# A change to a kernel

A Trainium2 kernel in raw Bass. Each change is traced through the code before it is run; then its result is given, and at the end why.

## The inputs

From the reference program:

~~~python
kernel_name = 'mk_xattn_ffn_d1_seqx_r8_18c863'
~~~

The reference program's inputs, by name, type and shape:

~~~text
x: float32 [8, 128, 512]
ctx_4096: float32 [8, 128, 512]
mask_1x1xSxS2_bk0: bool [1, 1, 128, 128]
L0_xattn_Wq: float32 [512, 4096]
L0_xattn_Wk: float32 [512, 1024]
L0_xattn_Wv: float32 [512, 1024]
L0_xattn_Wo: float32 [4096, 512]
L0_ffn_w1: float32 [1376, 512]
L0_ffn_w2: float32 [1376, 512]
L0_ffn_w3: float32 [512, 1376]
~~~

## The kernel

This version passes the check below. Parts that the changes do not touch are left out, as marked.

~~~python
import numpy as np
import concourse.bass as bass
import concourse.mybir as mybir
B, S, D = 8, 128, 512
TOK = B * S
KT = D // 128
NKV, G, DH = 8, 4, 128
NQ = NKV * G
HID = 1376
HT = -(-HID // 128)
HLAST = HID - 128 * (HT - 1)
BLK = 64
NFW = 11 * D
CH = 22 * BLK
# ... lines 15 to 32 left out
def build(nc, x_d, ctx_t, wk_d, wv_d, wq_d, wo_d, nf_d, nat_d, mask_t, table_d, out_d):
# ... lines 34 to 38 left out
    with ctx:
# ... lines 40 to 65 left out
        rows = sb("rows", [128, 2, 128])
# ... lines 67 to 126 left out
        dq12 = nc.dram_tensor("dq12_scratch", (128, 2 * NFW), f32, kind="Internal").ap()
        dq3 = nc.dram_tensor("dq3_scratch", (128, NFW), f32, kind="Internal").ap()
        tops_d = nc.dram_tensor("tops_scratch", (8, 4 * CH // BLK // 2, 128), f32, kind="Internal").ap()
        tops3_d = nc.dram_tensor("tops3_scratch", (2, 4, 4 * CH // 128, 128), f32, kind="Internal").ap()
        prjs = ctx.enter_context(nc.psum_tensor("prjs", [128, 2, 512], f32))
        bank = [ctx.enter_context(nc.psum_tensor(f"bank{i}", [128, 512], f32)) for i in range(2)]
        four = ctx.enter_context(nc.psum_tensor("four", [128, 4, 512], f32))
# ... lines 134 to 143 left out
        k_in = [sem("k_in0"), sem("k_in1")]
# ... lines 145 to 151 left out
        swapped = [sem("swapped0"), sem("swapped1")]
        vproj_done, v_copied = sem("vproj_done"), sem("v_copied")
        logits_done, tanh_done, exp_done, weights_done = (sem("logits_done"), sem("tanh_done"), sem("exp_done"),
                                                          sem("weights_done"))
        av_done, recip_done, an_done = sem("av_done"), sem("recip_done"), sem("an_done")
        at_done, at_hi, at_lo = sem("at_done"), sem("at_hi"), sem("at_lo")
        out_done, y_done = sem("out_done"), sem("y_done")
        wt_hi, wt_lo = sem("wt_hi"), sem("wt_lo")
        nat_in, nf_turned, rows_done, rows_out, scale_in = (sem("nat_in"), sem("nf_turned"), sem("rows_done"),
                                                            sem("rows_out"), sem("scale_in"))
        gate_done, silu_done, h_done, h_hi, h_lo = (sem("gate_done"), sem("silu_done"), sem("h_done"), sem("h_hi"),
                                                    sem("h_lo"))
        mask_step, key_swapped = sem("mask_step"), sem("key_swapped")
        down_done, final_done, stored = sem("down_done"), sem("final_done"), sem("stored")
        block = ctx.enter_context(nc.Block())
        def wait(eng, what, value):
            if not isinstance(value, int) or value > 0:
                eng.wait_ge(what, value)
        NSTEP = NKV * B
        NUNIT = NKV * 2 * G
        AHEAD = 8
        def unit_parts(u):
            return u // 8, u % 8 // 4, u % 4
        NK = 16
        WQ0, WO0 = 24, 28
        FIRST_POOL = (6, *range(8, 13), 14, *range(16, 21), 22, 24, 26)
        NF_BUF = [nfa, nfv, nfx]
        def nf_bufs(c):
            if c == 0:
                return nfv, nfa
            if c > NKV:
                return [(nfw, nfa), (nfv, nfy), (nfa, nfv)][c - NKV - 1]
            return NF_BUF[(2 * c - 4) % 3], NF_BUF[(2 * c - 3) % 3]
        def nf_stored(c):
            return 16 * (c + 1)
        SCALES = [(1, 0), (0, 0), (1, 1)] + ([x for c in range(2, 9) for x in ((1, c), (0, c - 1))]
                                            + [(0, 8), (1, 9), (1, 10), (0, 9), (1, 11), (0, 10), (0, 11)])
        def scale_value(which, c):
            upto = SCALES[:SCALES.index((which, c)) + 1]
# ... lines 191 to 197 stand in the diff
        def split(eng, n):
            if n <= WO0:
                early_pool = len([m for m in range(n) if m in FIRST_POOL])
                wait(eng, piece_lo, early_pool)
                wait(eng, piece_lo_dve, n - early_pool)
            else:
                eng.wait_ge(piece_lo, n - WO0 + len(FIRST_POOL))
        def source(n):
            if 4 <= n < 12:
                return early[:, n - 4, :], early_in[n - 4], 16
            return stage[:, n % 4, :], piece_in[n % 4], 16 * (1 if n < 4 else n // 4 - 1)
        def parts(n):
            if 1 <= n <= 4 or 12 <= n < 16:
                k, half = (n - 1, 0) if n <= 4 else (n - 12, 1)
                return cth[:, k, half * 512:half * 512 + 512], ctl[:, k, half * 512:half * 512 + 512]
            if n < 12:
                kv = max(0, n - 4)
                return wch[kv // 4][:, kv % 4, :], wcl[kv // 4][:, kv % 4, :]
            k = n % 4
            if n < WQ0:
                return wch[n // 4 - 4][:, k, :], wcl[n // 4 - 4][:, k, :]
            return wqh[:, k, :, :].rearrange("p k n -> p (k n)"), wql[:, k, :, :].rearrange("p k n -> p (k n)")
        STAGED = 20
        UNITS = [(0, 0), (1, 0), (0, 1), (1, 1)] + [(t, half) for t in range(2, HT) for half in range(2)]
        def units_of(t):
            return UNITS.index((t, 1)) + 1
        def nf_values(v):
            return range(15 * (v - 3) // 11, 15 * (v - 2) // 11) if 3 <= v < 14 else range(0)
        def first_query(v):
# ... lines 227 to 233 stand in the diff
        def nf_items(slot):
            return STREAM[nf_before(slot):nf_before(slot + 1)] if slot >= 0 else []
        def nf_adds(slot):
            return [(c, i) for c, i in nf_items(slot) if i is not None]
        def nf_tops(slot):
            return [c for c, i in nf_items(slot) if i is None]
        def nf_norms(slot):
            return [c + 1 for c, i in nf_items(slot) if i == 9 and c not in (8, 11)]
        def nf_finished(slot):
            return [c for c, i in nf_items(slot) if i == 14]
        def nf_signs(slot):
            return nf_adds(slot + 1)
        def nf_mask(c, i):
            n = 15 * c + i
# ... lines 248 to 253 stand in the diff
            return prj[b % 2][:, :] if b < 4 else avp[:, b % 2, :]
        @block.sync
        def _(sp):
            def piece(n, src, slot):
                split(sp, n - 3)
                sp.dma_start(stage[:, slot, :], src).then_inc(piece_in[slot], 16)
            def first_piece(n):
                if n >= 12:
                    split(sp, n - 3 if n >= 16 else n - 11)
                if n >= 16:
                    src = wv_d[n - 16] if n < WQ0 else wq_d[n - WQ0]
                elif 1 <= n <= 4 or n >= 12:
                    src = ctx_t[n - 1 if n <= 4 else n - 8]
                else:
                    src = wk_d[max(0, n - 4)]
                dst, arrived, _ = source(n)
                sp.dma_start(dst, src).then_inc(arrived, 16)
            def nf_load(c):
                if c == 1:
                    sp.wait_ge(nf_above, 15)
                else:
                    sp.wait_ge(nf_out, nf_stored(c - 2))
                sp.dma_start(nf_bufs(c)[0][:, :], nf_d[:, c * CH:(c + 1) * CH]).then_inc(nf_in, 16)
            def nf_store(c):
                sp.wait_ge(nf_scaled, c + 1)
                to = dq3[:, (c - 8) * CH:(c - 7) * CH] if c >= 8 else dq12[:, c % 2 * NFW + c // 2 * CH:
                                                                           c % 2 * NFW + c // 2 * CH + CH]
                sp.dma_start(to, nf_bufs(c)[1][:, :]).then_inc(nf_out, 16)
            def nat_load(k):
                wait(sp, nf_max, 3 * k - 2)
# ... lines 284 to 299 stand in the diff
                        sp.wait_ge(nf_scaled, c)
                    else:
                        sp.wait_ge(nf_norm, c + 2 if c > 0 else 1)
                else:
                    wait(sp, nf_norm, c)
                    wait(sp, nf_scaled, c if c in (1, 9) else c - 1)
                if c < 8:
                    sp.wait_ge(rows_out, 16 * (c + 1))
                    for half in range(2):
                        at = 22 * which + 11 * half
                        sp.dma_start(scl[64 * half:64 * half + 64, :],
                                     tops_d[c, at:at + 11, :].rearrange("r h -> (r h)").partition_broadcast(64))\
                            .then_inc(scale_in, 16)
                    return
                sp.wait_ge(rows_out, 16 * 8 + 16 * 32)
                for part in range(4):
                    units = tops3_d[which, part, 11 * (c - 8):11 * (c - 7), :]
                    sp.dma_start(scl[32 * part:32 * part + 32, :],
                                 units.rearrange("u r -> (u r)").partition_broadcast(32)).then_inc(scale_in, 16)
            def nf_transfers(slot):
                for c in nf_norms(slot - 2):
                    scale_load(0, c - 1)
                for c in nf_finished(slot - 1):
                    nf_store(c)
                for c in nf_finished(slot - 2):
                    if c < 7:
                        nf_load(c + 2)
# ... lines 327 to 335 stand in the diff
            def swap(ru, slot):
                sp.wait_ge(cs_done, ru + 1)
                wait(sp, roped, ru - 1)
                part = products(ru, slot)
                sp.dma_start(sw[0:64, slot, :], part[64:128, 1, :]).then_inc(swapped[slot], 16)
                sp.dma_start(sw[64:128, slot, :], part[0:64, 1, :]).then_inc(swapped[slot], 16)
            def query_swap(u):
                if u < NUNIT:
                    swap(NK + u, u % 2)
            def k_store(u):
                wait(sp, roped, u + 1)
                sp.dma_start(ks_d[u % 8, u // 8], qT[:, u % 8 // 4, u % 4, :]).then_inc(k_out[u % 8], 16)
            def head_piece(p):
                kv, i = p // 8, p % 8
                if kv < NKV - 1:
                    src = wq_d[(kv + 1) * 4 + i] if i < 4 else wo_d[(kv + 1) * 4 + i - 4]
                    piece(32 + p, src, p % 4)
            for n in range(5):
                first_piece(n)
            sp.dma_start(tab[:, :, :], table_d).then_inc(tab_in, 16)
            sp.dma_start(mt8[:, :], mask_t).then_inc(mask_in, 16)
            for n in range(5, 16):
                first_piece(n)
            for u in range(NK):
                if u > 0:
# ... lines 361 to 370 stand in the diff
            k_store(NK - 1)
            for n in range(23, 28):
                first_piece(n)
# ... lines 374 to 386 stand in the diff
                if v == 8:
                    for i in range(8):
                        wait(sp, k_out[i], 32)
                    for i in range(4):
                        wait(sp, v_out[i], 16)
                    wait(sp, consts, 2)
                    sp.dma_start(kcur[:, 0, :], ks_d[0, 0]).then_inc(k_in[0], 16)
                    sp.dma_start(vcur[:, 0:4, 0:DH], vs_d[0, 0]).then_inc(v_in[0], 16)
                if v >= 14:
                    head_piece(2 * v - 28)
                    head_piece(2 * v - 27)
                c, b = v // B, v % B
                wait(sp, v_copied, v + 1)
                sp.dma_start(vs_d[4 * c:4 * c + 4, b // 4, :, b % 4, :].rearrange("k t d -> t k d"),
                             vst[:, v % 4, :].rearrange("t (k d) -> t k d", k=4)).then_inc(v_out[v % 4], 16)
# ... lines 402 to 407 stand in the diff
            def head(kv):
                last = kv == NKV - 1
                for b in range(B):
                    j = 8 * kv + b
                    head_piece(j + 4)
                    if b == 0 and kv > 0:
                        wait(sp, av_done, j)
                        sp.dma_start(vcur[:, 4:8, 0:DH], vs_d[kv, 1]).then_inc(v_in[1], 16)
                    if b == 4 and not last:
                        wait(sp, av_done, j)
                        sp.dma_start(vcur[:, 0:4, 0:DH], vs_d[kv + 1, 0]).then_inc(v_in[0], 16)
                    query_swap(j + AHEAD)
                    if b in (1, 5) and not last:
                        wait(sp, logits_done, j + 3)
                        sp.dma_start(kcur[:, b // 4, :], ks_d[kv + 1, b // 4]).then_inc(k_in[b // 4], 16)
                    nf_transfers(j)
                    if j == 1:
                        nf_load(2)
                    if j == 4:
# ... lines 427 to 437 stand in the diff
                wait(sp, wt_lo, n - 3)
                col = (n % 2) * NFW + (n // 2) * D
                sp.dma_start(stage[:, n % 4, :], dq12[:, col:col + D]).then_inc(piece_in[n % 4], 16)
            sp.dma_start(kcur[:, 1, :], ks_d[0, 1]).then_inc(k_in[1], 16)
            sp.dma_start(vcur[:, 4:8, 0:DH], vs_d[0, 1]).then_inc(v_in[1], 16)
            nf_store(0)
            for kv in range(NKV):
                head(kv)
            def w3_in(n):
                m = 2 * HT + n
                sp.wait_ge(nf_out, nf_stored(8 + ((n + 1) * D - 1) // CH))
                wait(sp, wt_lo, m - 3)
                sp.dma_start(stage[:, m % 4, :], dq3[:, n * D:(n + 1) * D]).then_inc(piece_in[m % 4], 16)
            for n in range(4, 6):
                weights_in(n)
            for n in range(2 * HT):
                if n % 2 == 0 and n + 6 < 2 * HT:
                    last_column = (n // 2 + 4) * D - 1
# ... lines 456 to 461 stand in the diff
                    scale_load(1, 10)
                for c in nf_norms(NSTEP + n - 1):
                    scale_load(0, c - 1)
                for c in nf_finished(NSTEP + n - 1):
                    nf_store(c)
                    if c < 11:
                        scale_load(*((1, c + 2) if c < 10 else (0, 11)))
# ... lines 469 to 475 stand in the diff
                w3_in(n)
            for i, b in enumerate((0, 2, 4, 5, 1, 3, 6, 7)):
                wait(sp, final_done, i + 1)
                sp.dma_start(out_d[b], y[:, b, :]).then_inc(stored, 16)
            wait(sp, stored, 16 * B)
        @block.tensor
        def _(pe):
            def three(out, pairs):
                n = len(pairs)
                for i, (wh, wl, mh, ml) in enumerate(pairs):
                    nc.tensor.matmul(out, wh, mh, start=i == 0, stop=False)
                    nc.tensor.matmul(out, wh, ml, start=False, stop=False)
                    last = nc.tensor.matmul(out, wl, mh, start=False, stop=i == n - 1)
                return last
            def transpose4(out, src, p=128):
                for i in range(4):
                    last = nc.tensor.transpose(out[0:p, i * 128:(i + 1) * 128], src(i), tab[:, 2, :])
                return last
            def q_unit(u):
                kv, half, g = unit_parts(u)
                if half == 0:
                    split(pe, WQ0 + g + 1 if kv == 0 else 8 * kv + 25 + g)
                wait(pe, cs_done, NK + u - 1)
                o, cs = prj[u % 2][:, :], slice(half * 512, (half + 1) * 512)
                for k in range(KT):
                    nc.tensor.matmul(o, wqh[:, g, k, :], xh[:, k, cs], start=k == 0, stop=False)
                    nc.tensor.matmul(o, wqh[:, g, k, :], xl[:, k, cs], start=False, stop=False)
                    last = nc.tensor.matmul(o, wql[:, g, k, :], xh[:, k, cs], start=False, stop=k == KT - 1)
                last.then_inc(proj_done, 1)
            def out_unit(j):
                kv, b = j // B, j % B
                if b == 0:
                    split(pe, 8 * kv + 32)
                pe.wait_ge(at_lo, j + 1)
                wait(pe, y_done, j - 1)
                for k in tops_turned(j - 1):
                    pe.wait_ge(rows_done, k + 1)
                o, slot = prj2[j % 2][:, :], j % 4
                wh, wl = woh[kv % 2], wol[kv % 2]
# ... lines 515 to 527 left out
            def turn_tops(k, j=0):
                pe.wait_ge(nf_max, 3 * k + 3 if k < 8 else 36)
                wait(pe, rows_done, k)
                wait(pe, y_done, j)
                out = tops_bank(k, j)
                if k < 8:
                    last = nc.tensor.transpose(out[0:44, 0:128], tops[:, :, :].rearrange("p w b -> p (w b)"), tab[:, 2, :])
                else:
                    for w in range(2):
                        last = nc.tensor.transpose(out[0:88, w * 128:w * 128 + 128], tops3[:, w, :], tab[:, 2, :])
                last.then_inc(nf_turned, 1)
            pe.wait_ge(consts, 2)
            for i in range(2):
                nc.tensor.matmul(lgp[:, 0:448], ones[:, :], vcur[:, 0:4, 0:112], start=True, stop=True)
            for u in range(NK):
                half, kv = u // 8, u % 8
                wait(pe, cs_done, u - 1)
                cs = slice(half * 512, (half + 1) * 512)
                wh, wl, o = wch[kv // 4][:, kv % 4, :], wcl[kv // 4][:, kv % 4, :], key_pair[u % 2][:, 0, :]
                if u == 0:
                    for k in range(KT):
                        ks = slice(k * 128, (k + 1) * 128)
                        pe.wait_ge(piece_hi, k + 2)
                        nc.tensor.matmul(o, wh[:, ks], cth[:, k, cs], start=k == 0, stop=False)
                        split(pe, k + 2)
                        nc.tensor.matmul(o, wl[:, ks], cth[:, k, cs], start=False, stop=False)
                        last = nc.tensor.matmul(o, wh[:, ks], ctl[:, k, cs], start=False, stop=k == KT - 1)
                else:
                    pe.wait_ge(piece_hi, 5 + u if half == 0 else 16)
                    split(pe, 5 if half == 0 else 16)
                    for k in range(KT):
                        ks = slice(k * 128, (k + 1) * 128)
                        nc.tensor.matmul(o, wh[:, ks], cth[:, k, cs], start=k == 0, stop=False)
                        nc.tensor.matmul(o, wh[:, ks], ctl[:, k, cs], start=False, stop=False)
                    if half == 0:
                        split(pe, 5 + u)
                    for k in range(KT):
                        ks = slice(k * 128, (k + 1) * 128)
                        last = nc.tensor.matmul(o, wl[:, ks], cth[:, k, cs], start=False, stop=k == KT - 1)
                last.then_inc(proj_done, 1)
                if u == 1:
                    pe.wait_ge(masks, 1)
                    pe.wait_ge(consts, 1)
                    nc.tensor.matmul(trp[:, 0:S], ones[:, :], maskf[:, :], start=True, stop=True)\
# ... lines 572 to 578 stand in the diff
                if s == 0:
                    pe.wait_ge(roped, NK + 8 * kv + 4 * h + 4)
                    pe.wait_ge(k_in[h], 16 * kv + 16)
                wait(pe, weights_done, j)
                nc.tensor.matmul(lgp[:, :], kcur[:, h, s * 128:(s + 1) * 128],
                                 qT[:, h, :, s * 128:(s + 1) * 128], start=True, stop=True).then_inc(logits_done, 1)
            for v in range(16):
                c, b = v // B, v % B
                if v % B == 0:
                    split(pe, 20 + 4 * c)
                wait(pe, v_copied, v - 1)
                bs = slice(b * 128, (b + 1) * 128)
                three(prj2[v % 2][:, :], [(cth[:, k, bs], ctl[:, k, bs], wch[c][:, k, :], wcl[c][:, k, :])
# ... lines 592 to 603 stand in the diff
                kv, b = j // B, j % B
                pe.wait_ge(weights_done, j + 1)
                if b % 4 == 0:
                    pe.wait_ge(v_in[b // 4], 16 * kv + 16)
                wait(pe, an_done, j)
                for g in range(G):
                    av = nc.tensor.matmul(avp[:, g // 2, (g % 2) * (DH + 1):(g % 2 + 1) * (DH + 1)],
                                          eb[:, b % 2, g * 128:(g + 1) * 128], vcur[:, b, :],
                                          start=True, stop=True)
                av.then_inc(av_done, 1)
            def head(kv):
                last = kv == NKV - 1
                for b in range(B):
                    j = 8 * kv + b
                    pe.wait_ge(an_done, j + 1)
                    wait(pe, at_lo, j)
                    transpose4(trp, lambda g: nrm[:, b % 2, g * 128:(g + 1) * 128]).then_inc(at_done, 1)
                    if j + 1 < NSTEP:
                        weighted_values(j + 1)
                    if j + 3 < NSTEP:
                        logits(j + 3)
                    if j + AHEAD < NUNIT:
                        q_unit(j + AHEAD)
                    for k in tops_turned(j):
                        turn_tops(k, j)
                    if last and b in (4, 6):
                        token_transposes(b - 4)
                        token_transposes(b - 3)
                    if j + 1 < NSTEP:
                        out_unit(j)
            def token_transposes(b):
                pe.wait_ge(xn_done, B + b + 1)
                if b < 2:
                    pe.wait_ge(cs_done, NK + NUNIT)
                elif b == 4:
                    pe.wait_ge(an_done, NKV * B)
                if b in (2, 3, 6, 7):
                    pe.wait_ge(xt_lo, B + b - 1)
                transpose4(xt_bank(b), lambda k: sw[:, b % 2, k * 128:(k + 1) * 128]).then_inc(xt_done, 1)
# ... lines 643 to 660 left out
            out_unit(NSTEP - 1)
            token_transposes(4)
            token_transposes(5)
            pe.wait_ge(y_done, NSTEP - 1)
# ... lines 665 to 668 left out
            pe.wait_ge(y_done, NSTEP)
# ... lines 670 to 699 left out
        def _(act):
            def nf_above_bound(c, i):
# ... lines 702 to 707 left out
                if n == 15 * (NKV + 1):
                    act.wait_ge(out_done, NSTEP)
# ... lines 710 to 715 left out
                if n < 36:
                    hi = woh0[:, slot, :] if n < 32 else flat(wqh[:, slot, :, :])
                    act.wait_ge(*((vproj_done, 8) if n < 32 else (proj_done, NK + 5 + slot)))
                else:
                    kv = (n - 32) // 8
                    if n % 8 < 4:
                        hi = flat(wqh[:, slot, :, :])
                        act.wait_ge(proj_done, NK + 8 * kv + 5 + slot)
                    else:
                        hi = woh[(kv + 1) % 2][:, slot, :]
                        act.wait_ge(*((out_done, 8 * kv) if kv > 0 else (vproj_done, 16)))
                nc.scalar.activation(hi, stage[:, slot, :], ACT.Copy).then_inc(piece_hi, 1)
            def flat(ap):
                return ap.rearrange("p k n -> p (k n)")
            def first_hi(n):
                src, arrived, value = source(n)
                if 16 <= n < WQ0:
                    act.wait_ge(proj_done, n - 7)
                act.wait_ge(arrived, value)
                nc.scalar.activation(parts(n)[0], src, ACT.Copy).then_inc(piece_hi, 1)
            def first_token_hi(i):
                act.wait_ge(xt_done, i + 1)
                nc.scalar.activation(xh[:, :, i * 128:(i + 1) * 128],
                                     trp[:, :].rearrange("p (k t) -> p k t", k=KT), ACT.Copy).then_inc(xt_hi, 1)
            def key_swap(u):
                act.wait_ge(proj_done, u + 1)
                pair = key_pair[u % 2]
                nc.scalar.activation(pair[0:64, 1, :], pair[64:128, 0, :], ACT.Copy)
                nc.scalar.activation(pair[64:128, 1, :], pair[0:64, 0, :], ACT.Copy).then_inc(key_swapped, 1)
            def tops_rows(k, j=0):
                act.wait_ge(nf_turned, k + 1)
                wait(act, rows_out, 16 * k)
                src = tops_bank(k, j)
                if k < 8:
                    op = nc.scalar.activation(rows[0:44, 0, :], src[0:44, 0:128], ACT.Copy)
                else:
                    op = nc.scalar.activation(rows[0:88, :, :].rearrange("p w d -> p (w d)"), src[0:88, 0:256], ACT.Copy)
                op.then_inc(rows_done, 1)
            for n in range(7):
# ... lines 755 to 761 stand in the diff
                if u == 0:
                    act.dma_start(y[:, :, :], x_d.rearrange("b s d -> s b d")).then_inc(x_in, 16)
                if u == 4:
                    act.dma_start(nfv[:, :], nf_d[:, 0:CH]).then_inc(nf_in, 16)
                if u >= 11:
                    first_token_hi(u - 11)
                if u >= 10:
                    first_hi(u + 6)
            act.wait_ge(consts, 3)
            for v in range(16):
                act.wait_ge(vproj_done, v + 1)
                wait(act, v_out[v % 4], 16 * (v // 4))
# ... lines 774 to 780 stand in the diff
                for i in nf_values(v + 1):
                    nf_above_bound(0, i)
                if 9 <= v < 13:
                    high(28 + v - 9)
            high(32)
            def weights(j):
                act.wait_ge(logits_done, j + 1)
                nc.scalar.activation(lgp[:, :], lgp[:, :], ACT.Tanh, scale=MULT / CAP).then_inc(tanh_done, 1)
                act.wait_ge(tanh_done, j + 1)
                nc.scalar.activation(lgp[:, :], lgp[:, :], ACT.Exp, scale=CAP).then_inc(exp_done, 1)
            def values(j):
                act.wait_ge(recip_done, j + 1)
                for g in range(G):
                    last = nc.scalar.activation(nrm[:, j % 2, g * 128:(g + 1) * 128],
                                                avp[:, g // 2, (g % 2) * (DH + 1):(g % 2) * (DH + 1) + DH],
                                                ACT.Copy, scale=rs[:, g:g + 1])
                last.then_inc(an_done, 1)
            def head(kv):
                last = kv == NKV - 1
                for b in range(B):
                    j = 8 * kv + b
                    signs = nf_signs(j)
                    act.wait_ge(at_done, j + 1)
                    wait(act, out_done, j - 3)
                    nc.scalar.activation(ath[:, j % 4, :], trp[:, :], ACT.Copy).then_inc(at_hi, 1)
                    for c, i in signs[0:1]:
                        nf_above_bound(c, i)
                    if j + 3 < NSTEP:
                        weights(j + 3)
                    if j + 2 < 8 * NKV - 8:
                        high(34 + j)
                    if j + 1 < NSTEP:
                        values(j + 1)
                    for k in tops_turned(j):
                        tops_rows(k, j)
                    if last and b in (2, 3):
                        weight_hi(b - 2)
                    if last and b == 5:
                        weight_hi(2)
                    if last and b in (4, 6):
# ... lines 821 to 863 left out
            for n in range(len(UNITS)):
# ... lines 865 to 880 left out
                for c, i in nf_signs(NSTEP + n):
                    nf_above_bound(c, i)
            for n in range(2, HT):
                down_hi(n)
                for c, i in nf_signs(NSTEP + 2 * HT + n - 2):
                    nf_above_bound(c, i)
        @block.vector
        def _(dve):
            def as_f32(ap):
                return ap.bitcast(f32)
            def nf_top(k):
# ... lines 892 to 897 left out
                else:
                    at = slice(22 * (k - 8), 22 * (k - 7))
                    top, inverse = tops3[:, 0, at], tops3[:, 1, at]
# ... lines 901 to 903 left out
                nc.vector.scalar_tensor_tensor(nfg[:, :], top, 0.0, top, ALU.is_equal, ALU.add).then_inc(nf_max, 1)
                dve.wait_ge(nf_max, 3 * k + 2)
                nc.vector.reciprocal(inverse, nfg[:, :]).then_inc(nf_max, 1)
            def nf_add(c, i):
                n, to = 15 * c + i, nf_bufs(c)[1][:, :]
                acc = wide if c in (9, 10) else to
                if i < 14:
                    to = acc
                dve.wait_ge(nf_above, n + 1)
                if i == 0:
                    if c == 1:
                        dve.wait_ge(vproj_done, 16)
                    if c == NKV + 2:
                        dve.wait_ge(out_done, NSTEP)
                        dve.wait_ge(nf_acc, n)
                    op = nc.vector.tensor_scalar(to, nf_mask(c, i), STEPS[0], NF4_CODE[0], ALU.mult, ALU.add)
                else:
                    dve.wait_ge(nf_acc, n)
                    op = nc.vector.scalar_tensor_tensor(to, nf_mask(c, i), STEPS[i], acc,
                                                        ALU.mult, ALU.add)
# ... lines 924 to 954 left out
            def mask_rows():
# ... lines 956 to 959 left out
                nc.vector.tensor_tensor(maskf[:, :], maskf[:, :], nomask[:, :], ALU.add)
# ... lines 961 to 963 left out
            def ln_moments(k, tokens, ahead=0):
# ... lines 965 to 973 left out
                nc.vector.tensor_scalar(veps[:, bs], mv[:, bs, 1], EPS, None, ALU.add).then_inc(ln_var, 1)
            def ln_rstd(k, tokens):
# ... lines 976 to 981 left out
                nc.vector.tensor_scalar(corr[:, bs], corr[:, bs], -0.5, 1.5, ALU.mult, ALU.add).then_inc(ln_step, 1)
# ... lines 983 to 988 left out
            def normalise(b, to):
                nc.vector.tensor_scalar(to[:, b % 2, :], y[:, b, :], mv[:, b, 0:1], rstd[:, b:b + 1],
# ... lines 991 to 1051 left out
            def add_out(unit):
                dve.wait_ge(out_done, unit + 1)
                nc.vector.tensor_tensor(y[:, unit % 8, :], prj2[unit % 2][:, :], y[:, unit % 8, :], ALU.add)\
# ... lines 1055 to 1059 left out
            def head(kv):
                last = kv == NKV - 1
                for b in range(B):
# ... lines 1063 to 1071 left out
                    if j + 1 < NSTEP:
# ... lines 1073 to 1076 left out
                    for k in nf_tops(j):
                        nf_top(k)
                    if j + 3 < NSTEP:
# ... lines 1080 to 1085 left out
                    if last and b == 2:
                        dve.wait_ge(y_done, NSTEP - 6)
# ... lines 1088 to 1095 left out
                    if last and b == 4:
                        dve.wait_ge(y_done, NSTEP - 4)
# ... lines 1098 to 1106 left out
                    if last and b == 6:
                        dve.wait_ge(y_done, NSTEP - 2)
# ... lines 1109 to 1124 left out
            add_out(NSTEP - 1)
            dve.wait_ge(y_done, NSTEP)
# ... lines 1127 to 1147 left out
            for n in range(len(UNITS)):
# ... lines 1149 to 1161 left out
                for c, i in nf_adds(NSTEP + n):
                    nf_add(c, i)
            for n in range(2, HT):
                w3_low(n)
                for c, i in nf_adds(NSTEP + 2 * HT + n - 2):
                    nf_add(c, i)
            outs = [prj[0][:, :], prj[1][:, :], prj2[0][:, :], prj2[1][:, :], avp[:, 0, :], avp[:, 1, :], lgp[:, :]]
            for i, b in enumerate((0, 2, 4, 5, 1, 3, 6, 7)):
                dve.wait_ge(down_done, i + 1)
                nc.vector.tensor_tensor(y[:, b, :], outs[b % 7], y[:, b, :], ALU.add).then_inc(final_done, 1)
        @block.gpsimd
        def _(pool):
# ... lines 1174 to 1183 left out
            def rope(ru, slot, dst):
                pool.wait_ge(cs_done, ru + 1)
                pool.wait_ge(swapped[slot], 32 * ((ru - NK) // 2 + 1))
                nc.gpsimd.tensor_tensor(dst, products(ru, slot)[:, 0, :], sw[:, slot, :], ALU.add).then_inc(roped, 1)
            def key_rope(u, dst):
                pool.wait_ge(cs_done, u + 1)
                part = products(u, u % 2)
                nc.gpsimd.tensor_tensor(dst, part[:, 0, :], part[:, 1, :], ALU.subtract).then_inc(roped, 1)
# ... lines 1192 to 1214 left out
                if u < 6:
                    first_low((8, 9, 10, 11, 12, 14)[u])
                if u == 7:
                    power(0, range(B))
                if 10 <= u < 15:
                    first_low(u + 6)
            nf_normalise(0)
            for n in (22, 24, 26):
                first_low(n)
            pool.wait_ge(masks, 2)
            def query_rope(u):
                kv, half, g = unit_parts(u)
                if u < 8:
                    pool.wait_ge(k_out[u], 32)
                else:
                    pool.wait_ge(logits_done, 8 * (kv - 1) + 4 * half + 4)
                rope(NK + u, u % 2, qT[:, half, g, :])
            for u in range(AHEAD - 1):
                if u == AHEAD - 3:
                    weight_low(32)
                if u == AHEAD - 2:
                    weight_low(33)
                query_rope(u)
                if u in (1, 2):
                    for n in (26 + 2 * u, 27 + 2 * u):
                        weight_low(n)
                if u == 3:
                    nf_rescale(0)
            nf_normalise(1)
            query_rope(AHEAD - 1)
            def head(kv):
                last = kv == NKV - 1
                for b in range(B):
                    j = 8 * kv + b
                    for c in nf_norms(j - 1):
                        nf_normalise(c)
                    for c in nf_finished(j - 1):
                        nf_rescale(c)
                    if j + 2 < 8 * NKV - 8:
# ... lines 1254 to 1260 stand in the diff
            for kv in range(NKV):
                head(kv)
            power(4, range(6, B))
            for n, (t, half) in enumerate(UNITS):
                cs = slice(half * 512, (half + 1) * 512)
                pool.wait_ge(h_hi, n + 1)
                nc.gpsimd.tensor_tensor(hl[:, t, cs], hf[:, n % 2, :], hh[:, t, cs].bitcast(f32), ALU.subtract)\
                    .then_inc(h_lo, 1)
                for c in nf_norms(NSTEP + n):
                    nf_normalise(c)
                for c in nf_finished(NSTEP + n):
                    nf_rescale(c)
            nf_rescale(NKV + 3)
def kernel(x, ctx_4096, mask_1x1xSxS2_bk0, L0_xattn_Wq, L0_xattn_Wk, L0_xattn_Wv, L0_xattn_Wo,
           L0_ffn_w1, L0_ffn_w2, L0_ffn_w3):
    import concourse.bacc as bacc
    from concourse.bass_utils import run_bass_kernel_spmd
    f = np.ascontiguousarray
    x, ctx_ = np.asarray(x), np.asarray(ctx_4096)
    ct = ctx_.reshape(TOK, D).T.reshape(KT, 128, 2, 512).transpose(2, 0, 1, 3).reshape(8, 128, 512)
    wk = np.asarray(L0_xattn_Wk).reshape(KT, 128, NKV, 128).transpose(2, 1, 0, 3).reshape(8, 128, 512)
    wv = np.asarray(L0_xattn_Wv).reshape(KT, 128, 2, 512).transpose(2, 0, 1, 3).reshape(8, 128, 512)
    wq = np.asarray(L0_xattn_Wq).reshape(KT, 128, NQ, 128).transpose(2, 1, 0, 3).reshape(NQ, 128, 512)
    wo = np.asarray(L0_xattn_Wo).reshape(NQ, 128, D)
    w1, w2, w3 = (np.asarray(w) for w in (L0_ffn_w1, L0_ffn_w2, L0_ffn_w3))
    w12 = [np.pad(w, ((0, HT * 128 - HID), (0, 0))).reshape(HT, 128, KT, 128) for w in (w1, w2)]
    by_unit = [w.transpose(3, 0, 2, 1).reshape(128, NFW) for w in w12]
    by_hid = [w.transpose(1, 0, 2, 3).reshape(128, NFW) for w in w12]
    third = np.pad(w3, ((0, 0), (0, HT * 128 - HID))).reshape(2, 128, 2, HT, 128).transpose(4, 3, 2, 0, 1)
    by_row = np.pad(w3.reshape(2, 128, 43, BLK).transpose(1, 0, 2, 3), ((0, 0), (0, 0), (0, 1), (0, 0)))
    def in_turn(ws, last):
        return np.concatenate([w[:, q * CH:(q + 1) * CH] for q in range(4) for w in ws] + [last.reshape(128, NFW)], axis=1)
    nf, nat = in_turn(by_unit, third), in_turn(by_hid, by_row)
    mask = f(np.asarray(mask_1x1xSxS2_bk0)[0, 0].T)
    inv = (np.float32(1.0) / np.float32(10000.0) ** (np.arange(0, DH, 2, dtype=np.float32) / np.float32(DH))).astype(np.float32)
    phase = np.tile(np.arange(S, dtype=np.float32)[None, :] * inv[:, None], (2, 1)).astype(np.float32)
    sign = np.where(np.arange(DH) < DH // 2, 1.0, -1.0)[:, None]
    table = np.stack([np.cos(phase), sign * np.sin(phase), np.eye(128)], axis=1).astype(np.float32)
    nc = bacc.Bacc("TRN2", target_bir_lowering=False, num_devices=1, dynamic_dma_scratch_size=4096)
# ... lines 1300 to 1307 left out
~~~

## The check

Each version is built for the chip and then run in the instruction-level simulator with its race detector on. The run must end, and the outputs must be finite and agree with the reference within bounds. A version can fail by a data race, a semaphore race, a deadlock, NaN or inf, wrong values, a read of memory that it has not written, or a refusal by the build. The simulator fills memory that was never written with NaN and refuses most reads of bytes that still belong to an earlier tile.

## Change 1, to the kernel above

~~~diff
--- before.py
+++ after.py
@@ -191,7 +191,7 @@
             return sum(32 if n < 8 else 64 for _, n in upto)
         ADDS = [(c, i) for c in range(1, 12) for i in range(15)]
         STREAM = [x for n, add in enumerate(ADDS)
-                  for x in ([(n // 9 + 2, None)] if n % 9 == 0 and n < 90 else []) + [add]]
+                  for x in ([(n // 6 + 2, None)] if n % 6 == 0 and n < 60 else []) + [add]]
         LOOP_ITEMS = STREAM.index((9, 0))
         def products(ru, slot):
             return (cs_start if ru < NK + AHEAD else cs_loop)[:, slot, :, :]
@@ -227,7 +227,7 @@
             return {7: 0, 9: 1, 11: 2, 12: 3, 13: 4, 14: 5, 15: 6}.get(v)
         def nf_before(slot):
             if slot <= NSTEP:
-                return LOOP_ITEMS * min(max(0, slot - 1), 55) // 55
+                return LOOP_ITEMS * min(max(0, slot - 1), 57) // 57
             if slot <= NSTEP + 2 * HT:
                 return LOOP_ITEMS + 34 * min(max(slot - NSTEP - 2, 0), 20) // 20
             return min(LOOP_ITEMS + 34 + max(0, 3 * (slot - NSTEP - 2 * HT) - 1), len(STREAM))
@@ -248,6 +248,9 @@
             return nfp[:, n % 2, :] if c == 0 else (nfq if c <= NKV else nfz)[:, n % 5, :]
         def tops_bank(k, j):
             return lgp if k < 2 else prj2[(j - 1) % 2]
+        def rows3_pieces(slot):
+            first = [j for j in range(NSTEP) if 11 in nf_tops(j)][0] + 2
+            return [p for p in range(32) if first + p // 3 == slot]
         def tops_turned(j):
             return [min(k, 8) for k in nf_tops(j - 1) if k < 8 or k == 11]
         def xt_bank(b):
@@ -284,16 +287,13 @@
                 sp.dma_start(nat[:, :], nat_d[:, k * CH:(k + 1) * CH]).then_inc(nat_in, 16)
             def rows_store(k):
                 sp.wait_ge(rows_done, k + 1)
-                if k < 8:
-                    sp.dma_start(tops_d[k], rows[0:44, 0, :]).then_inc(rows_out, 16)
-                    return
-                for which in range(2):
-                    for part in range(4):
-                        to = tops3_d[which, part].rearrange("(n q a) r -> q a n r", q=2, a=2)
-                        for q, first in enumerate((part // 2, 21 + (part + 1) // 2)):
-                            for a in range(2):
-                                at = 44 * a + first
-                                sp.dma_start(to[q, a], rows[at:at + 21:2, which, :]).then_inc(rows_out, 16)
+                sp.dma_start(tops_d[k], rows[0:44, 0, :]).then_inc(rows_out, 16)
+            def rows3_store(piece):
+                which, part, q, a = piece // 16, piece // 4 % 4, piece // 2 % 2, piece % 2
+                sp.wait_ge(rows_done, 9)
+                at = 44 * a + (21 + (part + 1) // 2 if q else part // 2)
+                sp.dma_start(tops3_d[which, part].rearrange("(n q a) r -> q a n r", q=2, a=2)[q, a],
+                             rows[at:at + 21:2, which, :]).then_inc(rows_out, 16)
             def scale_load(which, c):
                 if which == 0:
                     if c in (8, 11):
@@ -327,9 +327,11 @@
                         scale_load(1, c + 2)
                     if c == 7:
                         scale_load(0, 8)
-                for k in nf_tops(slot - 2):
-                    if k < 8 or k == 11:
-                        rows_store(min(k, 8))
+                for k in tops_turned(slot - 1):
+                    if k < 8:
+                        rows_store(k)
+                for piece in rows3_pieces(slot):
+                    rows3_store(piece)
                 for k in nf_tops(slot - 1):
                     if k < 11:
                         nat_load(k + 1)
@@ -361,10 +363,10 @@
                     k_store(u - 1)
                 if u == 3:
                     nat_load(0)
-                if u == 11:
+                if u == 13:
                     rows_store(0)
                     nat_load(1)
-                if u == 12:
+                if u == 14:
                     scale_load(1, 0)
                 for n in {4: (16,), 5: (17,), 6: (18,), 7: (19,), 13: (20,), 14: (21,), 15: (22,)}.get(u, ()):
                     first_piece(n)
@@ -374,13 +376,11 @@
             for v in range(16):
                 if v == 7:
                     scale_load(0, 0)
-                if v == 13:
-                    rows_store(1)
-                    nat_load(2)
                 if v == 14:
                     nf_load(1)
                 if v == 15:
-                    scale_load(1, 1)
+                    rows_store(1)
+                    nat_load(2)
                 if v == 5:
                     for n in range(28, 32):
                         piece(n, wo_d[n - WO0], n % 4)
@@ -402,6 +402,7 @@
                 u = first_query(v)
                 if u is not None:
                     query_swap(u)
+            scale_load(1, 1)
             query_swap(AHEAD - 1)
             for i in range(4):
                 wait(sp, v_out[i], 64)
@@ -427,11 +428,12 @@
                         scale_load(1, 2)
                     if last and b == 1:
                         sp.wait_ge(proj_done, NK + NUNIT)
-                        nf_load(9)
-                        scale_load(1, 9)
                         sp.wait_ge(nf_out, nf_stored(7))
                         for n in range(4):
                             weights_in(n)
+                        nf_load(9)
+                    if last and b == 4:
+                        scale_load(1, 9)
             def weights_in(n):
                 if n < 4:
                     split(sp, 8 * NKV + 24)
@@ -456,6 +458,9 @@
                     sp.wait_ge(nf_out, nf_stored(2 * (last_column // CH) + 1))
                     weights_in(n + 6)
                     weights_in(n + 7)
+                if n == 19:
+                    for m in range(4):
+                        w3_in(m)
                 if n == 0:
                     sp.wait_ge(nf_out, nf_stored(8))
                     nf_load(10)
@@ -469,7 +474,7 @@
                 for c in nf_finished(NSTEP + n - 2):
                     if c < 10:
                         nf_load(c + 2)
-            for n in range(8):
+            for n in range(4, 8):
                 w3_in(n)
             nf_store(11)
             for n in range(8, HT):
@@ -572,7 +577,7 @@
                         .then_inc(mask_count, 1)
                 if u >= 11:
                     first_transposes(u - 11)
-                if u == 9:
+                if u == 11:
                     turn_tops(0)
             def logits(j):
                 kv, h, s = j // B, j % B // 4, j % 4
@@ -592,12 +597,13 @@
                                           for k in range(KT)]).then_inc(vproj_done, 1)
                 if v < 3:
                     first_transposes(5 + v)
-                if v == 11:
+                if v == 13:
                     turn_tops(1)
                 u = first_query(v)
                 if u is not None:
                     pe.wait_ge(xt_lo, 8)
                     if v == 15:
+                        pe.wait_ge(rows_done, 2)
                         logits(0)
                     q_unit(u)
             def weighted_values(j):
@@ -755,7 +761,7 @@
                 first_hi(n)
             for u in range(NK):
                 key_swap(u)
-                if u == 10:
+                if u == 12:
                     tops_rows(0)
                 for n in {0: (7, 8), 1: (9, 10), 2: (11, 12), 3: (13, 14), 4: (15,)}.get(u, ()):
                     first_hi(n)
@@ -774,7 +780,7 @@
                 nc.scalar.activation(vst[:, v % 4, :], prj2[v % 2][:, :], ACT.Copy).then_inc(v_copied, 1)
                 if v < 3:
                     first_token_hi(5 + v)
-                if v == 12:
+                if v == 14:
                     tops_rows(1)
                 for n in {0: (22, 23), 1: (24,), 2: (25, 26), 3: (27,)}.get(v, ()):
                     first_hi(n)
@@ -1254,7 +1260,7 @@
                         weight_low(34 + j)
                     if j + AHEAD < NUNIT:
                         query_rope(j + AHEAD)
-                    if last and b == 3:
+                    if last and b == 5:
                         nf_normalise(9)
                     if last and b in (2, 4, 6):
                         power(b // 2, range(b - 2, b))
~~~

### Trace

1. The diff, hunk by hunk.
   - `STREAM`: tops every 6 adds instead of 9.
   - `nf_before`: divisor 57 instead of 55.
   - New `rows3_pieces`.
   - `rows_store` loses its k=8 branch; `rows3_store(piece)` takes it, reading `rows` and writing `tops3_d`, `rows_out`.
   - `nf_transfers`: stores keyed on `tops_turned(slot - 1)` plus pieces.
   - Startup on sync: `rows_store(0)`, `nat_load(1)`, `scale_load(1, 0)`, `rows_store(1)`, `nat_load(2)`, `scale_load(1, 1)` move later.
   - Last head: `nf_load(9)` moves after `weights_in`, `scale_load(1, 9)` to b==4.
   - `w3_in(0..3)` moves to n==19 (`stage`, `piece_in`).
   - PE: `turn_tops(0)` to u==11, `turn_tops(1)` to v==13 (bank `lgp`), new wait `rows_done` 2 before `logits(0)`.
   - ACT: `tops_rows(0)` to u==12, `tops_rows(1)` to v==14.
   - Pool: `nf_normalise(9)` to b==5.

2. Stream by hand. NSTEP = 64, and `n < 60` at step 6 still gives ten tops, k = 2..11, so `LOOP_ITEMS` = 120 + 10 = 130 as before. Top k sits at index 7(k-2). With 130·m//57 and m = slot-1 at the lower edge, tops k = 2..11 fall in slots 1, 4, 7, 10, 13, 16, 19, 22, 25, 29. (8,14), index 129, falls in slot 57. By slot 58 all 130 items are out, so none is skipped before the tail formula starts at 130.

3. Do the 32 pieces match the removed nest? `piece // 16`, `piece // 4 % 4`, `piece // 2 % 2`, `piece % 2` enumerate which, part, q, a in the old order. `first` becomes 21 + (part+1)//2 for q=1 and part//2 for q=0. The largest `at` is 44+21+2 = 67, so the slice ends at 88, inside the 88 written rows. `first` slot is 29 + 2 = 31, and p//3 reaches 10, so slots 31..41 carry all of them.

4. Who orders `rows` and `rows_out` around the pieces? `turn_tops(8, 30)` and `tops_rows(8, 30)` run at j=30. ACT first executes `wait(act, rows_out, 16 * k)` = 128, then increments `rows_done` to 9. Each piece waits for 9, so `rows_store(7)` has fully landed before piece 0 starts. Counts below 128 therefore cannot be met by piece increments. No later `tops_rows` rewrites `rows`.

5. Does any load of `tops3_d` come before piece 31? It waits `16 * 8 + 16 * 32` = 640. SP must have issued all pieces earlier on its own queue. (6,14) is n=89, index 99, slot 44; the call with c+2 = 8 comes at slot 46, after 41. The wait is on the full total, as the Trainium skill's DMA page asks for a count of landed data. Closed.

6. Ordinary stores: top 3, slot 4, turned at j=5, stored in transfers of slot 6, the same slot distance as the old `nf_tops(slot - 2)`. `scale_load(1, 3)` follows (1,14) (index 17, slot 8) at slot 10. Later tops are even further ahead of their scales: top 5 is stored at 12, needed at about 26.

7. `nat`: load k+1 goes out at slot+1 and waits `nf_max`, 3k-2 for the k being loaded, so the previous top has read it. Tops are three slots apart, and no load must precede its own consumer's slot in a cycle.

8. Bank `prj2` under new turning steps 2, 5, 8, 11, 14, 17, 30: `turn_tops` waits `y_done` j, so the add of out unit j-1 has emptied `prj2[(j - 1) % 2]`. The next writer of that bank, `out_unit(j + 1)`, waits `rows_done` through `tops_turned(j)`. The step parity does not matter.

9. `lgp` at startup. `turn_tops(0)` at PE u==11 comes after `first_transposes(0)`; ACT reads it at u==12 after `key_swap(12)`, needing only PE unit 12. `turn_tops(1)` waits `rows_done` 1. Could `logits(0)` at v==15 overwrite `lgp` while ACT still copies at v==14? The old distance is gone: PE's v=15 wait covers only `v_copied` 14. The new `pe.wait_ge(rows_done, 2)` orders it. ACT at v=14 needs `vproj_done` 15, `v_out[2]` at 48 (stores v=2, 6, 10), `nf_turned` 2 and `rows_out` 16; SP issued all of those before its v=15. No cycle.

10. SP at u==13 waits `rows_done` 1 from ACT u=12, and u==14 waits `rows_out` 16. PE and ACT do not need SP's later pieces to get there. `nat_load(1)` is two units later; DVE's position of `nf_top(1)` is in omitted lines. Nothing printed places it before key unit 13.

11. `scale_load(1, 1)` after the v loop waits `rows_out` 32, `nf_norm` 1, `nf_scaled` 1. Pool's `nf_rescale(0)` follows `query_rope(3)`, whose swap was issued at v=12. Pool's `nf_normalise(1)` then meets that scale, and `query_swap(7)` follows on SP before `query_rope(7)`. The scale order (1,0), (0,0), (1,1) of `SCALES` holds.

12. Last head. At j=57 SP waits `nf_stored(7)`; (7,14) is slot 51, stored at 52. `weights_in` needs `split(88)`, and Pool's last `weight_low(87)` is at j=53. `nf_load(9)` keeps the wait on `proj_done` ahead of it. `scale_load(1, 9)` waits `nf_scaled` 9; `nf_rescale(8)` is at Pool j=58 and needs scale (0,8), issued at SP slot 53. At j=60 it is met, and Pool's `nf_normalise(9)` at j=61 comes after it. The first mask of c=9 is in ACT's n=1 unit, later still. Whether some buffer of omitted lines aliases the chain that now ends at slot 57 rather than 55 cannot be read.

13. `w3_in(0..3)` at n==19: waits are `nf_stored` 8, 8, 9, 9 and `wt_lo` 19..22. Weights 20 and 21 were issued at n==14. (9,14), index 144, slot 74, is stored at n=11. (10,14) is slot 83, stored at n=20, so SP blocked at 19 withholds only that. Scale (1,11) and `nf_load(11)` went out at n=11 and n=12, so DVE's path to `wt_lo` 22 shows no need of SP past 19. Slot order 22..25 then 26 onward is kept on `piece_in`.

14. Weighing: the riskiest new access is `logits(0)` on `lgp` close after ACT's read, closed by `pe.wait_ge(rows_done, 2)`; next are the spread pieces, closed by `rows_done` 9 and the 640 total. The remaining doubt is in unprinted DVE placement and aliases. The forecast is a pass.

Verdict before the run: it passes the check (chance of passing: 77 in 100).

### Result

The version passed the check. It also gave the right result on a Trainium2 chip.

## Why change 1 passed

A near version failed with a data race:

~~~text
PsumBankConflict: PSUM bank conflict (core 0): PE WRITE(four) and the earlier Activation READ(four) both use PSUM bank 4, partitions 0-31, and nothing orders them: the earlier instruction is Activation instruction #106 and engine PE is only synchronized with Activation instructions through #104.
Prior Instruction I-5428 : ACT Activation wait:S[rows_out]>=16 out=[dt.float32@rows_set:[[256, 44], [1, 128]]] in=[dt.float32@four_set:[[2048, 44], [1, 128]], 0, 1, 0] func=ActivationFunctionType.Copy  update:S[rows_done]++1
[cut]
~~~

From that version to this one:

~~~diff
--- before.py
+++ after.py
@@ -604,4 +604,5 @@
                     pe.wait_ge(xt_lo, 8)
                     if v == 15:
+                        pe.wait_ge(rows_done, 2)
                         logits(0)
                     q_unit(u)
~~~

The fragile place is `lgp`. This change moves `turn_tops(1)` to PE's v==13 and `tops_rows(1)` to ACT's v==14, while `logits(0)` still writes `lgp[:, :]` at PE's v==15. The wait already there, `wait(pe, v_copied, v - 1)`, asks for 14, which is ACT's copy at v=13, before `tops_rows(1)`. Before the change `tops_rows(1)` stood at v==12, so that same count covered it.

What keeps it right now is `pe.wait_ge(rows_done, 2)`: the read carries `.then_inc(rows_done, 1)`, and as the second such read it brings the count to 2. The near version lacks that line alone. Its message names the read: I-5428, Activation, 44 rows of 128, `wait:S[rows_out]>=16`, `update:S[rows_done]++1`, which fits k=1. PE was ordered only through Activation #104, and the read is #106. The PE write is named only as `four`; it is likely `logits(0)`.

The deciding rule is in the message and the Trainium skill's PSUM page alike: two engines may not touch one bank and quadrant unless something orders them. The pieces of the last store are held by `rows_done` 9 and the 640 total. The passing run also gave the right result on the chip; the near version there is not run.

The trace in hindsight. The forecast was right, and step 9 decided it: it named the lost distance and the new wait, which the near version's message confirms. Step 7 is false in "Tops are three slots apart": step 2's own slots end 25, 29, a gap of four. Step 13 is false in "withholds only that": at n==20 the same loop over (10,14) also issues `scale_load(0, 11)`, and the later `w3_in` calls wait behind it too. Step 9 is false in "SP issued all of those": `vproj_done` and `nf_turned` are incremented by PE, and SP issues only the stores behind `v_out[2]` and `rows_out`. None of these changes the outcome. Steps 10, 12 and 13 leaned on left-out DVE lines or aliases; the pass settles those doubts for this program. The other counts recheck, among them slots 1 to 29, 57, 46 and 53, and waits 128 and 640.

To carry over. When a PSUM read on one engine is moved later, recount which of its instructions the next writer's existing wait covers; if the count stops before the read, look for a wait on the read's own increment.
